# LoRA causal attention and a 64-expert, top-8 feed-forward

A Trainium2 kernel in raw Bass, and a series of changes to it. Each change is traced through the code, then its result is given.

The kernel projects tokens with LoRA-adjusted weights, runs causal attention over 8 groups of 4 heads, and sends each token through 8 of 64 experts. For each group, `pe` computes scores into a four-slot `MX` ring, `dve` reduces them to row maxima, and `put_row` moves the maxima by DMA from `m_row` into extra rows of `q_st`, so that the scores made for `act` to exponentiate already have them subtracted. Expert work runs over 192 tiles in rings of 6: `sp` loads tokens and weights, `pe`, `act` and `dve` compute, `act` fills `fy`, and `sp` stores it to `y_sorted`. `pool` then gathers rows of `y_sorted` for the final sum. Counting semaphores order the engines and DMAs: `mrow_in` counts the `put_row` DMAs, `y_out` the tile stores, `mx_full` and `mx_done` the maximum ring.

## The inputs

The reference program's inputs, by name, type and shape:

~~~text
L0_attn_x: float32 [2, 1024, 256]
L0_attn_lora_start_indices: int32 [4]
L0_attn_Wq: float32 [256, 256]
L0_attn_Aq: float32 [4, 16, 256]
L0_attn_Bq: float32 [4, 256, 16]
L0_attn_Wk: float32 [256, 256]
L0_attn_Ak: float32 [4, 16, 256]
L0_attn_Bk: float32 [4, 256, 16]
L0_attn_Wv: float32 [256, 256]
L0_attn_Av: float32 [4, 16, 256]
L0_attn_Bv: float32 [4, 256, 16]
L0_attn_Wo: float32 [256, 256]
L0_attn_Ao: float32 [4, 16, 256]
L0_attn_Bo: float32 [4, 256, 16]
L0_ffn_gate_w: float32 [64, 256]
L0_ffn_Wg: float32 [64, 96, 256]
L0_ffn_Wu: float32 [64, 96, 256]
L0_ffn_Wd: float32 [64, 256, 96]
~~~

## The kernel

This version passes the check below. Parts that the changes do not touch are left out, as marked.

~~~python
from contextlib import ExitStack
import numpy as np
import concourse.bass as bass
from concourse import mybir
F32, BF16, I32 = mybir.dt.float32, mybir.dt.bfloat16, mybir.dt.int32
ALU, ACT, AX = mybir.AluOpType, mybir.ActivationFunctionType, mybir.AxisListType.X
P = 128
BATCH, SEQ, D = 2, 1024, 256
H, DK = 16, 16
N_LORA, RANK = 4, 16
E, TOPK, INTER = 64, 8, 96
TOK = BATCH * SEQ
NT = TOK // P
DC = D // P
HG = 4
NG = BATCH * H // HG
HALF = DK // 2
PARTS = 3
Q_PART, K_PART = (0, 0, 0, 1, 1, 2), (0, 1, 2, 0, 1, 0)
SROWS = len(Q_PART) * DK
XROWS = SROWS + PARTS
CH = 512
NT_FFN = TOK * TOPK // P + E
GU = 2 * INTER
NEG = -1.0e30
EPS = 1e-5
STEPS = [(c, j) for c in range(2) for j in range(4 * (c + 1))]
EXP = [(c, j, h, max(0, P * j - CH * c)) for c, j in STEPS for h in range(HG)]
MAXU = [(t // 4, t, h, kc, min(CH, P * (t + 1) - CH * kc))
        for t in range(8) for h in range(HG) for kc in range(t // 4 + 1)]
ST_INC = 16 * (2 * len(Q_PART) + 1)
ROW_INC = 16 * HG
N_EXP, N_MAX, N_STEP = len(EXP), len(MAXU), len(STEPS)
N_MAX0 = sum(1 for m in MAXU if m[0] == 0)
MX_RING, EX_RING, P_RING = 4, 2, 3
MX_HEAD = N_MAX + 1
MX_BODY = N_MAX + 2
MROW1_AT = 6
MAX_FROM = 8
MAX_AT = [MAX_FROM + k * (N_EXP - MAX_FROM) // N_MAX for k in range(N_MAX)]
MROW0_AFTER = N_MAX0 + 4
def row_fill(c, g):
    if c == 1:
        return MX_HEAD + MX_BODY * g
    return MX_HEAD + MX_BODY * (g - 1) + 1 + MROW0_AFTER if g else N_MAX
RING = 6
def build(nc, x, lora, w_qkv, w_o, lora_a, lora_ao, lora_b, gate, w_gu, w_d, cos, sin, consts, rowc, out):
    ctx = ExitStack()
    with ctx:
        def sb(name, shape, dt=F32):
            return ctx.enter_context(nc.sbuf_tensor(name, shape, dt))
        def sem(name):
            return ctx.enter_context(nc.semaphore(name))
        def dram(name, shape, dt=F32):
            return nc.dram_tensor(name, shape, dt, kind="Internal").ap()
# ... lines 56 to 71 left out
        def cut(at, n, shape=None, dt=F32):
            v = arena[:, at:at + n]
            if dt != F32:
                v = v.bitcast(dt)
            return v if shape is None else v.rearrange(shape[0], **shape[1])
# ... lines 77 to 136 left out
        YG = 12
        rec = [cut(CH * r, CH) for r in range(2)]
        yg = [cut(1024 + 256 * r, 256) for r in range(YG)]
        ps = ctx.enter_context(nc.psum_tensor("ps", [P, 8, CH], F32))
        MX = [ps[:, k, :] for k in range(4)]
        EX = [ps[:, 4 + k, :] for k in range(2)]
        PV = [ps[:, 6 + c, :] for c in range(2)]
# ... lines 144 to 150 left out
        v_out = [sem(f"v_out{r}") for r in range(2)]
        qk_ps, rope_free, rot_ok, p1_ok = sem("qk_ps"), sem("rope_free"), sem("rot_ok"), sem("p1_ok")
        r_ok, p2_ok, p3_ok = sem("r_ok"), sem("p2_ok"), sem("p3_ok")
        parts_out = [sem(f"parts_out{r}") for r in range(2)]
        exp_in, exp_out, before_ok = sem("exp_in"), sem("exp_out"), sem("before_ok")
        rank_ps, tcol_ok, te_ps, route_ok = sem("rank_ps"), sem("tcol_ok"), sem("te_ps"), sem("route_ok")
        sorted_ok = sem("sorted_ok")
        minus_ok = sem("minus_ok")
        st_in = [sem(f"st_in{u}") for u in range(2)]
        mx_full, mx_done, ex_full, ex_done = sem("mx_full"), sem("mx_done"), sem("ex_full"), sem("ex_done")
        pv_done, pv_copied, m_ok, m_step = sem("pv_done"), sem("pv_copied"), sem("m_ok"), sem("m_step")
        mrow_in = [sem(f"mrow_in{c}") for c in range(2)]
        f_in = [sem(f"f_in{r}") for r in range(RING)]
        y_out = [sem(f"y_out{r}") for r in range(RING)]
        fxt_ps, fxt_ok, gu_ps, th_ok = sem("fxt_ps"), sem("fxt_ok"), sem("gu_ps"), sem("th_ok")
        fa_ok, z_ok, zt_ps, zt_ok = sem("fa_ok"), sem("z_ok"), sem("zt_ps"), sem("zt_ok")
        y_ps, y_ok = sem("y_ps"), sem("y_ok")
        yg_in = [sem(f"yg_in{r}") for r in range(YG)]
        den_ps, rec_ok, o_ok, pr_ps = sem("den_ps"), sem("rec_ok"), sem("o_ok"), sem("pr_ps")
        attn_ok, moe_step, out_done = sem("attn_ok"), sem("moe_step"), sem("out_done")
        QK = [(b, c, w) for b in range(BATCH) for c in range(2) for w in range(2)]
        block = ctx.enter_context(nc.Block())
        @block.sync
        def _(sp):
            def ffn_loads():
                sp.wait_ge(route_ok, 1)
                sp.wait_ge(sorted_ok, 16 * NT * TOPK)
                xv = x_sorted.rearrange("(t p) d -> t p d", p=P)
                yv = y_sorted.rearrange("(t p) d -> t p d", p=P)
                def load(t, r):
                    e = sp.value_load(tile_e[0:1, bass.ds(t, 1)], min_val=0, max_val=E - 1)
                    sp.dma_start(fx[r], xv[bass.ds(t, 1)].rearrange("a p d -> (a p) d")).then_inc(f_in[r], 16)
                    sp.dma_start(fw[r].rearrange("p c i -> p (c i)"), w_gu[bass.ds(e, 1)].rearrange("a p i -> (a p) i")).then_inc(f_in[r], 16)
                    sp.dma_start(fd[r][:, :], w_d[bass.ds(e, 1)].rearrange("a p i -> (a p) i")).then_inc(f_in[r], 16)
                def store(t, r):
                    sp.dma_start(yv[bass.ds(t, 1)].rearrange("a p d -> (a p) d"), fy[r]).then_inc(y_out[r], 16)
                for r in range(RING):
                    load(r, r)
                with sp.Fori(1, NT_FFN // RING) as i:
                    for r in range(RING):
                        t = i * RING + r
                        sp.wait_ge(y_ps, t - RING + 1)
                        load(t, r)
                        sp.wait_ge(y_ok, t - RING + 1)
                        store(t - RING, r)
                for r in range(RING):
                    t = NT_FFN - RING + r
                    sp.wait_ge(y_ok, t + 1)
                    store(t, r)
            xv = x.rearrange("(t p) d -> p t d", p=P)
            for k in range(4):
                sp.dma_start(xs[:, 4 * k:4 * k + 4, :], xv[:, 4 * k:4 * k + 4, :]).then_inc(x_in0[k], 16)
            sp.dma_start(cin[:, :, :], consts).then_inc(const_in, 16)
            sp.dma_start(iota_t[:, :], rowc).then_inc(const_in, 16)
            sp.dma_start(starts[:, :], lora.partition_broadcast(E)).then_inc(lora_in, 16)
            sp.dma_start(lb[0:E, :, :], lora_b).then_inc(lora_in, 16)
            sp.dma_start(la[0:E, :, :], lora_a).then_inc(lora_in, 16)
            sp.dma_start(lao[0:E, :, :], lora_ao).then_inc(lora_in, 16)
            sp.dma_start(w_in[:, :, :, :], w_qkv).then_inc(lora_in, 16)
            sp.dma_start(wo_in[:, :, :], w_o).then_inc(lora_in, 16)
            sp.dma_start(gw[:, :, :], gate).then_inc(lora_in, 16)
            sp.dma_start(cs, cos).then_inc(const_in, 16)
            sp.dma_start(sn, sin).then_inc(const_in, 16)
            sp.wait_ge(zero_ok, 1)
            per = NT_FFN * P // P
            fill = x_sorted.rearrange("(p r) d -> p r d", p=P)
            for k in range(per // 8):
                sp.dma_start(fill[:, 8 * k:8 * k + 8, :].rearrange("p r d -> p (r d)"), zeros).then_inc(filled, 16)
            for t in range(NT):
                sp.wait_ge(v_ok, t + 1)
                sp.dma_start(v_rows[t], vst[:, t % 2, :, :].rearrange("p h d -> p (h d)")).then_inc(v_out[t % 2], 16)
            for n, (b, c, w) in enumerate(QK):
                sp.wait_ge(p3_ok, n + 1)
                for k in range(PARTS):
                    for a in range(2):
                        dst = qk_parts[w, k, b * H:(b + 1) * H, a * HALF:(a + 1) * HALF, c * CH:(c + 1) * CH]
                        sp.dma_start(dst, pp[n % 2][k][:, a, :]).then_inc(parts_out[n % 2], 16)
            for r in range(2):
                sp.wait_ge(parts_out[r], 16 * 6 * 4)
                sp.wait_ge(v_out[r], 16 * 8)
            def load_group(g, u):
                for w, st, order in ((0, q_st, Q_PART), (1, k_st, K_PART)):
                    for s, part in enumerate(order):
                        src = qk_parts[w, part, bass.ds(g * HG, HG), :, :].rearrange("h r t -> r h t")
                        sp.dma_start(st[u][s * DK:(s + 1) * DK, :, :], src).then_inc(st_in[u], 16)
            def group(g, u, v_src):
                load_group(g, u)
                sp.dma_start(v_st[u][:, :, :, :].rearrange("p j h d -> p j (h d)"), v_src).then_inc(st_in[u], 16)
            def v_of(g):
                b, hg = divmod(g, 4)
                return v_rows[8 * b:8 * b + 8, :, hg * 128:(hg + 1) * 128].rearrange("t p w -> p t w")
            def put_row(c, g):
                sp.wait_ge(mx_done, row_fill(c, g) + 1)
                u = g % 2
                for h in range(HG):
                    sp.dma_start(q_st[u][SROWS:XROWS, h, c * CH:(c + 1) * CH],
                                 m_row[c][PARTS * h:PARTS * (h + 1), :]).then_inc(mrow_in[c], 16)
            group(0, 0, v_of(0))
            put_row(0, 0)
            for g in range(NG):
                if g + 1 < NG:
                    if g:
                        sp.wait_ge(pv_done, N_STEP * g + P_RING)
                    group(g + 1, (g + 1) % 2, v_of(g + 1))
                put_row(1, g)
                if g + 1 < NG:
                    put_row(0, g + 1)
                if g == NG - 3:
                    ffn_loads()
            ov = out.rearrange("(t p) d -> p t d", p=P)
            for t in range(NT):
                sp.wait_ge(moe_step, TOPK * (t + 1))
                sp.dma_start(ov[:, t, :], xs[:, t, :]).then_inc(out_done, 16)
            sp.wait_ge(out_done, 16 * NT)
        @block.gpsimd
        def _(pool):
            nc.gpsimd.memset(zeros, 0.0).then_inc(zero_ok, 1)
            nc.gpsimd.memset(vst[:, :, :, :], 1.0).then_inc(zero_ok, 1)
            for n in range(len(QK)):
                pool.wait_ge(p2_ok, n + 1)
                nc.gpsimd.tensor_tensor(pp[n % 2][2][:, :, :], rr[:, :, :], pp[n % 2][1][:, :, :],
                                        ALU.subtract).then_inc(p3_ok, 1)
            pool.wait_ge(route_ok, 1)
            pool.wait_ge(filled, 16 * (NT_FFN // 8))
            pool.wait_ge(xn_ok, NT)
            for t in range(NT):
                for k in range(TOPK):
                    nc.gpsimd.indirect_dma_start(
                        out=x_sorted, out_offset=bass.IndirectOffsetOnAxis(ap=slot_i[:, t, k:k + 1], axis=0),
                        in_=xn[:, t, :], in_offset=None).then_inc(sorted_ok, 16)
            for r in range(RING):
                pool.wait_ge(y_out[r], 16 * (NT_FFN // RING))
            for n in range(NT * TOPK):
                t, k = divmod(n, TOPK)
                if n >= YG:
                    pool.wait_ge(moe_step, n - YG + 1)
                nc.gpsimd.indirect_dma_start(
                    out=yg[n % YG], out_offset=None, in_=y_sorted,
                    in_offset=bass.IndirectOffsetOnAxis(ap=slot_i[:, t, k:k + 1], axis=0)).then_inc(yg_in[n % YG], 16)
        @block.scalar
        def _(act):
            act.wait_ge(var_ok, 1)
            nc.scalar.activation(rstd[:, 1, :], rstd[:, 0, :], ACT.Sqrt).then_inc(std_ok, 1)
            for n in range(NT // 2):
                act.wait_ge(xt_ps, n + 1)
                nc.scalar.activation(
                    xnT[:, :, 2 * P * n:2 * P * (n + 1)].rearrange("p c (a t) -> p a c t", a=2),
                    ps[:, n % 2, :].rearrange("p (a c t) -> p a c t", a=2, c=DC), ACT.Copy).then_inc(xt_ok, 1)
            act.wait_ge(zero_ok, 2)
            for t in range(NT):
                act.wait_ge(vl_ps, t + 1)
                if t >= 2:
                    act.wait_ge(v_out[t % 2], 16 * (t // 2))
                nc.scalar.activation(vst[:, t % 2, :, 0:DK],
                                     ps[:, t % 4, 0:D].rearrange("p (h d) -> p h d", h=H), ACT.Copy).then_inc(v_ok, 1)
            for n in range(len(QK)):
                act.wait_ge(rot_ok, n + 1)
                if n >= 2:
                    act.wait_ge(parts_out[n % 2], 16 * 6 * (n // 2))
                nc.scalar.activation(pp[n % 2][0][:, :, :], oo[:, :, :], ACT.Copy).then_inc(p1_ok, 1)
                act.wait_ge(r_ok, n + 1)
                nc.scalar.activation(pp[n % 2][1][:, :, :], rr[:, :, :], ACT.Copy).then_inc(p2_ok, 1)
            act.wait_ge(exp_in, 1)
            nc.scalar.activation(wts[:, :, :], tmp[:, :, :], ACT.Exp).then_inc(exp_out, 1)
            act.wait_ge(filled, 16 * (NT_FFN // 8))
            act.sem_inc(ex_done, EX_RING)
            act.sem_inc(pv_copied, 2)
            def group(g):
                for n, (c, j, h, off) in enumerate(EXP):
                    s = n // HG
                    act.wait_ge(ex_full, g * N_EXP + n + 1)
                    if n % HG == 0:
                        act.wait_ge(pv_done, g * N_STEP + s + 1)
                    nc.scalar.activation(probs[s % P_RING][:, h, off:CH], EX[n % EX_RING][:, off:CH], ACT.Exp,
                                         scale=0.25).then_inc(ex_done, 1)
                    if n == N_MAX0 + 6:
                        copy_pv(g, 0)
                copy_pv(g, 1)
            def copy_pv(g, c):
                act.wait_ge(pv_done, g * N_STEP + (4 if c == 0 else N_STEP) + P_RING)
                nc.scalar.activation(o_sb[:, bass.ds(g, 1), c * CH:(c + 1) * CH].rearrange("p a q -> p (a q)"),
                                     PV[c], ACT.Copy).then_inc(pv_copied, 1)
            with act.Fori(0, NG // 2 - 1) as i:
                for u in range(2):
                    group(i * 2 + u)
            def slot_work(s, k):
                static = isinstance(s, int)
                if not static or s < NT_FFN:
                    act.wait_ge(fxt_ps, s + 1)
                    if not static or s >= 2:
                        act.wait_ge(gu_ps, s - 1)
                    nc.scalar.activation(fxT[k % 2][:, :, :], ps[:, k % 2, 0:D].rearrange("p (c t) -> p c t", c=DC),
                                         ACT.Copy).then_inc(fxt_ok, 1)
                if not static or 1 <= s < NT_FFN + 1:
                    t = s - 1
                    act.wait_ge(gu_ps, t + 1)
                    if not static or t >= 2:
                        act.wait_ge(z_ok, t - 1)
                    nc.scalar.activation(fth[(k - 1) % 2][:, :], ps[:, 2 + (k - 1) % 2, 0:INTER], ACT.Tanh,
                                         scale=0.5).then_inc(th_ok, 1)
                if not static or 3 <= s < NT_FFN + 3:
                    t = s - 3
                    act.wait_ge(y_ps, t + 1)
                    if static and t >= RING:
                        act.wait_ge(y_out[t % RING], 16 * (t // RING))
                    elif not static:
                        act.wait_ge(y_out[(k - 3) % RING], (turn[0] - (k % RING < 3)) * 16)
                    nc.scalar.activation(fy[(k - 3) % RING], ps[:, 6 + (k - 3) % 2, 0:D], ACT.Copy).then_inc(y_ok, 1)
            turn = [0]
            for s in range(RING):
                slot_work(s, s)
            with act.Fori(1, NT_FFN // RING) as i:
                turn[0] = i
                for r in range(RING):
                    slot_work(i * RING + r, r + RING)
            for s in range(NT_FFN, NT_FFN + 3):
                slot_work(s, s)
            for g in (NG - 2, NG - 1):
                group(g)
        @block.tensor
        def _(pe):
            pe.wait_ge(const_ok, 1)
            for n in range(NT // 2):
                pe.wait_ge(xn_ok, 2 * n + 2)
                if n >= 2:
                    pe.wait_ge(xt_ok, n - 1)
                for a in range(2):
                    for c in range(DC):
                        at = (a * DC + c) * P
                        mm = nc.tensor.transpose(ps[:, n % 2, at:at + P], xn[:, 2 * n + a, c * P:(c + 1) * P], ident[:, :])
                mm.then_inc(xt_ps, 1)
            n = 0
            pe.wait_ge(lora_in, 16 * 7)
            for b in range(BATCH):
                pe.wait_ge(b_ok, b + 1)
                for w in range(5):
                    if n >= 2:
                        pe.wait_ge(w_ok, n - 1)
                    for c in range(2):
                        if w < 3:
                            lhsT, rhs = la[0:E, w, c * P:(c + 1) * P], lbs[0:E, b, w, :]
                        else:
                            lhsT, rhs = lao[0:E, 2 * (w - 3) + c, :], lbs[0:E, b, 3, :]
                        mm = nc.tensor.matmul(ps[:, 2 + n % 2, c * D:(c + 1) * D], lhsT, rhs, start=True, stop=True)
                    mm.then_inc(lora_ps, 1)
                    n += 1
            pe.wait_ge(xt_ok, NT // 2)
            pe.wait_ge(w_ok, 10)
            for t in range(NT):
                if t >= 4:
                    pe.wait_ge(v_ok, t - 3)
                    pe.wait_ge(logit_ok, t - 3)
                for c in range(DC):
                    nc.tensor.matmul(ps[:, t % 4, 0:D], xnT[:, c, t * P:(t + 1) * P], w_eff[:, t // 8, 2, c, :],
                                     start=(c == 0), stop=(c == DC - 1))
                for c in range(DC):
# ... lines 407 to 419 left out
            pe.wait_ge(before_ok, 1)
            for t in range(NT):
                at = ps[:, t // 8, (t % 8) * E:(t % 8 + 1) * E]
                nc.tensor.matmul(at, tri_b, chosen_b[:, t, :], start=True, stop=False)
                nc.tensor.matmul(at, ones_b, before_b[:, t, :], start=False, stop=True)
            nc.tensor.matmul(ps[:, 2, 0:E], ones_b, before_b[:, NT, :], start=True, stop=True).then_inc(rank_ps, 1)
            pe.wait_ge(tcol_ok, 1)
            nc.tensor.matmul(ps[0:1, 3, 0:NT_FFN], ones_b[0:E, 0:1], tcmp_b[0:E, 0:NT_FFN],
                             start=True, stop=True).then_inc(te_ps, 1)
            pe.wait_ge(route_ok, 1)
            pe.sem_inc(pv_done, P_RING)
            pe.wait_ge(minus_ok, 1)
            def max_unit(k, fill, slot_, u, wait):
                c, t, h, kc, w = MAXU[k]
                if wait:
                    pe.wait_ge(mx_done, fill - MX_RING + 1)
                o = MX[slot_ % MX_RING][:, 0:w]
                diag = kc == t // 4
                mm = nc.tensor.matmul(o, q_st[u][0:SROWS, h, t * P:(t + 1) * P], k_st[u][0:SROWS, h, kc * CH:kc * CH + w],
                                      start=True, stop=not diag)
                if diag:
                    mm = nc.tensor.matmul(o[:, w - P:w], ident_b[:, :], mask_qk[:, :], start=False, stop=True)
                mm.then_inc(mx_full, 1)
            def max_row(c, fill, slot_, n_ready, wait=True):
                pe.wait_ge(m_ok, n_ready)
                pe.wait_ge(mx_done, fill - MX_RING + 1)
                o = MX[slot_ % MX_RING].bitcast(BF16)
                for t in range(4):
                    mm = nc.tensor.transpose(o[0:12, t * P:(t + 1) * P], m_parts[c][:, t, :, :].rearrange("p h s -> p (h s)"),
                                             ident_b[:, :])
                mm.then_inc(mx_full, 1)
            def pv(g, s, u):
                c, j = STEPS[s]
                off = max(0, P * j - CH * c)
                pe.wait_ge(ex_done, g * N_EXP + HG * (s + 1) + EX_RING)
                if j == 0:
                    pe.wait_ge(pv_copied, g * 2 + c + 1)
                for h in range(HG):
                    mm = nc.tensor.matmul(PV[c][32 * h:32 * h + 32, off:CH], v_st[u][:, j, h, :],
                                          probs[s % P_RING][:, h, off:CH], start=(j == 0), stop=(j == 4 * c + 3),
                                          skip_group_check=True)
                mm.then_inc(pv_done, 1)
            def group(i, u, last=False):
                g = i * 2 + u
                fill = g * MX_BODY + MX_HEAD
                slot_ = MX_HEAD + MX_BODY * u
                k = 0
                for n, (c, j, h, off) in enumerate(EXP):
                    if n == 0:
                        pe.wait_ge(mrow_in[0], (g + 1) * ROW_INC)
                    if n == N_MAX0:
                        pe.wait_ge(mrow_in[1], (g + 1) * ROW_INC)
                    pe.wait_ge(ex_done, g * N_EXP + n + 1)
                    o = EX[n % EX_RING]
                    diag = P * j >= CH * c
                    mm = nc.tensor.matmul(o[:, off:CH], k_st[u][0:XROWS, h, j * P:(j + 1) * P],
                                          q_st[u][0:XROWS, h, c * CH + off:(c + 1) * CH], start=True, stop=not diag)
                    if diag:
                        mm = nc.tensor.matmul(o[:, off:off + P], ident_b[:, :], mask_kq[:, :], start=False, stop=True)
                    mm.then_inc(ex_full, 1)
                    if n == MROW1_AT:
                        max_row(1, fill, slot_, g * 2 + 2)
                        fill, slot_ = fill + 1, slot_ + 1
                    while not last and k < N_MAX and MAX_AT[k] == n:
                        if k == 0:
                            pe.wait_ge(st_in[1 - u], (i + 1 + u) * ST_INC)
                        if k == MROW0_AFTER:
                            max_row(0, fill, slot_, g * 2 + 3)
                            fill, slot_ = fill + 1, slot_ + 1
                        max_unit(k, fill, slot_, 1 - u, True)
                        fill, slot_, k = fill + 1, slot_ + 1, k + 1
                    if n % HG == HG - 1 and n >= HG:
                        pv(g, n // HG - 1, u)
                pv(g, N_STEP - 1, u)
            pe.wait_ge(st_in[0], ST_INC)
            fill = 0
            for k in range(N_MAX):
                max_unit(k, fill, fill, 0, fill >= MX_RING)
                fill += 1
                if k == N_MAX - 1:
                    max_row(0, fill, fill, 1)
                    fill += 1
            with pe.Fori(0, NG // 2 - 1) as i:
                for u in range(2):
                    group(i, u)
            def slot_work(s, k):
                static = isinstance(s, int)
                if not static or s < NT_FFN:
                    pe.wait_ge(f_in[k % RING], (turn[0] + 1) * 48)
                    if not static or s >= 2:
                        pe.wait_ge(fxt_ok, s - 1)
                    for c in range(DC):
                        mm = nc.tensor.transpose(ps[:, k % 2, c * P:(c + 1) * P], fx[k % RING][:, c * P:(c + 1) * P], ident[:, :])
                    mm.then_inc(fxt_ps, 1)
                if not static or 1 <= s < NT_FFN + 1:
                    t, kt = s - 1, k - 1
                    pe.wait_ge(fxt_ok, t + 1)
                    if not static or t >= 2:
                        pe.wait_ge(z_ok, t - 1)
                    for c in range(DC):
                        mm = nc.tensor.matmul(ps[:, 2 + kt % 2, 0:GU], fxT[kt % 2][:, c, :], fw[kt % RING][:, c, :],
# ... lines 521 to 528 left out
                if not static or 3 <= s < NT_FFN + 3:
# ... lines 530 to 533 left out
                    nc.tensor.matmul(ps[:, 6 + kt % 2, 0:D], fzT[kt % 2][:, :], fd[kt % RING][:, :],
                                     start=True, stop=True).then_inc(y_ps, 1)
            turn = [0]
            pe.wait_ge(mx_done, MX_HEAD + MX_BODY * (NG - 2))
            pe.wait_ge(pv_copied, 2 * (NG - 2) + 2)
            for s in range(RING):
                slot_work(s, s)
            with pe.Fori(1, NT_FFN // RING) as i:
                turn[0] = i
                for r in range(RING):
                    slot_work(i * RING + r, r + RING)
# ... lines 545 to 573 left out
        def _(dve):
            step = [0]
            def link(ins):
                step[0] += 1
                ins.then_inc(dve_step, 1)
                dve.wait_ge(dve_step, step[0])
# ... lines 580 to 675 left out
            first = small[:, 384:448]
            link(nc.vector.tensor_tensor(first, ends, nt, ALU.subtract))
            link(nc.vector.tensor_scalar(first, first, float(P), 1.0, ALU.mult, ALU.add))
            link(nc.vector.tensor_tensor(small[0:E, 448:512], ends[0:E, :], ident[0:E, 0:E], ALU.mult))
            link(nc.vector.tensor_reduce(small[0:E, 512:513], small[0:E, 448:512], AX, ALU.add))
            nc.vector.tensor_scalar(tcmp_b[0:E, 0:NT_FFN], iota_t[:, 0:NT_FFN], small[0:E, 512:513], None,
                                    ALU.is_ge).then_inc(tcol_ok, 1)
            for k in range(2):
                s = slot[:, 8 * k:8 * k + 8, :]
                link(nc.vector.tensor_tensor(s, ps[:, k, :].rearrange("p (t e) -> p t e", e=E),
                                             first.unsqueeze(1).broadcast_to([P, 8, E]), ALU.add))
            link(nc.vector.tensor_tensor(slot[:, :, :], slot[:, :, :], chosen[:, :, :], ALU.mult))
            for t in range(NT):
                ins = nc.vector.max(stop8[:, t, :], slot[:, t, :])
            link(ins)
            nc.vector.tensor_scalar(slot_i[:, :, :], stop8[:, :, :], -1.0, None, ALU.add)
            for k in range(TOPK):
                link(nc.vector.tensor_tensor(tmp[:, :, :], slot[:, :, :], stop8[:, :, k:k + 1].broadcast_to([P, NT, E]),
                                             ALU.is_equal))
                link(nc.vector.tensor_tensor(tmp[:, :, :], tmp[:, :, :], wts[:, :, :], ALU.mult))
                link(nc.vector.tensor_reduce(w_top[:, :, k:k + 1], tmp[:, :, :], AX, ALU.add))
            dve.wait_ge(te_ps, 1)
            nc.vector.tensor_scalar(tile_e[:, :], ps[0:1, 3, 0:NT_FFN], float(E - 1), None, ALU.min).then_inc(route_ok, 1)
            for u in range(2):
                ins = nc.vector.memset(k_st[u][SROWS:XROWS, :, :], -1.0)
            ins.then_inc(minus_ok, 1)
            steps = [0]
            def drain_max(k, fill, slot_):
                c, t, h, kc, w = MAXU[k]
                dve.wait_ge(mx_full, fill + 1)
                nc.vector.tensor_reduce(mx[c][kc][:, t % 4, h:h + 1], MX[slot_ % MX_RING][:, 0:w], AX,
                                        ALU.max).then_inc(mx_done, 1)
            def split_max(c, done, base_):
                dve.wait_ge(mx_done, done)
                mo = m_parts[c]
                if c == 0:
                    nc.vector.tensor_copy(m_all[:, :, :], mx[0][0][:, :, :]).then_inc(m_step, 1)
                else:
                    nc.vector.tensor_tensor(m_all[:, :, :], mx[1][0][:, :, :], mx[1][1][:, :, :], ALU.max).then_inc(m_step, 1)
                dve.wait_ge(m_step, base_ + 1)
                nc.vector.tensor_copy(mo[:, :, :, 0], m_all[:, :, :]).then_inc(m_step, 1)
                dve.wait_ge(m_step, base_ + 2)
                nc.vector.tensor_tensor(m_res[:, :, :], m_all[:, :, :], mo[:, :, :, 0], ALU.subtract).then_inc(m_step, 1)
                dve.wait_ge(m_step, base_ + 3)
                nc.vector.tensor_copy(mo[:, :, :, 1], m_res[:, :, :]).then_inc(m_step, 1)
                dve.wait_ge(m_step, base_ + 4)
                nc.vector.tensor_tensor(mo[:, :, :, 2], m_res[:, :, :], mo[:, :, :, 1], ALU.subtract).then_inc(m_ok, 1)
            def row(c, slot_, fill, g):
                dve.wait_ge(mx_full, fill + 1)
                dve.wait_ge(mrow_in[c], g * ROW_INC)
                nc.vector.tensor_copy(m_row[c][0:12, :], MX[slot_ % MX_RING].bitcast(BF16)[0:12, 0:CH])\
                    .then_inc(mx_done, 1)
            def group(g, u, last=False):
                fill = g * MX_BODY + MX_HEAD
                slot_ = MX_HEAD + MX_BODY * u
                row(1, slot_, fill, g)
                fill, slot_ = fill + 1, slot_ + 1
                if last:
                    return
                for k in range(N_MAX):
                    if k == MROW0_AFTER:
                        row(0, slot_, fill, g + 1)
                        fill, slot_ = fill + 1, slot_ + 1
                    drain_max(k, fill, slot_)
                    fill, slot_ = fill + 1, slot_ + 1
                    if k == N_MAX0 - 1:
                        split_max(0, fill, (g + 1) * 8)
                split_max(1, fill, (g + 1) * 8 + 4)
            fill = 0
            for k in range(N_MAX):
                drain_max(k, fill, fill)
                fill += 1
                if k == N_MAX0 - 1:
                    split_max(0, fill, 0)
            row(0, fill, fill, 0)
            fill += 1
            split_max(1, fill, 4)
            with dve.Fori(0, NG // 2 - 1) as i:
                for u in range(2):
                    group(i * 2 + u, u)
            def slot_work(s, k):
                static = isinstance(s, int)
                if not static or 1 <= s < NT_FFN + 1:
                    t, kt = s - 1, k - 1
                    gu = ps[:, 2 + kt % 2, :]
                    dve.wait_ge(th_ok, t + 1)
                    if not static or t >= 2:
                        dve.wait_ge(z_ok, t - 1)
                    nc.vector.scalar_tensor_tensor(out=fa[kt % 2], in0=fth[kt % 2][:, :], scalar=1.0, in1=gu[:, 0:INTER],
                                                   op0=ALU.add, op1=ALU.mult).then_inc(fa_ok, 1)
                    dve.wait_ge(fa_ok, t + 1)
                    if not static or t >= 2:
                        dve.wait_ge(zt_ps, t - 1)
                    nc.vector.tensor_tensor(fz[kt % 2][:, :], fa[kt % 2], gu[:, INTER:GU], ALU.mult).then_inc(z_ok, 1)
                if not static or 2 <= s < NT_FFN + 2:
                    t, kt = s - 2, k - 2
                    dve.wait_ge(zt_ps, t + 1)
                    if not static or t >= 2:
                        dve.wait_ge(y_ps, t - 1)
# ... lines 775 to 804 left out
def kernel(L0_attn_x, L0_attn_lora_start_indices, L0_attn_Wq, L0_attn_Aq, L0_attn_Bq, L0_attn_Wk, L0_attn_Ak,
# ... lines 806 to 830 left out
    cos, sin = np.tile(np.cos(ang), (H, 1)), np.tile(np.sin(ang), (H, 1))
# ... lines 832 to 847 left out
    args = {k: nc.dram_tensor(k, v.shape, mybir.dt.from_np(v.dtype), kind="ExternalInput").ap()
            for k, v in arrays.items()}
    out = nc.dram_tensor("out", (TOK, D), F32, kind="ExternalOutput").ap()
# ... lines 851 to 854 left out
~~~

## The check

Each version is built for the chip and then run in the instruction-level simulator with its race detector on. The run must end, and the outputs must be finite and agree with the reference within bounds. A version can fail by a data race (a PSUM bank conflict among them), a semaphore race, a deadlock, NaN or inf, wrong values, a read of memory that it has not written, or a refusal by the build. The simulator fills memory that was never written with NaN and refuses most reads of bytes that still belong to an earlier tile.

## Change 1, to the kernel above

This one passes the check and is taken as given; a later change starts from it.

~~~diff
--- before.py
+++ after.py
@@ -197,6 +197,8 @@
                     t = NT_FFN - RING + r
                     sp.wait_ge(y_ok, t + 1)
                     store(t, r)
+            for s in mrow_in + y_out:
+                sp.sem_inc(s, 16)
             xv = x.rearrange("(t p) d -> p t d", p=P)
             for k in range(4):
                 sp.dma_start(xs[:, 4 * k:4 * k + 4, :], xv[:, 4 * k:4 * k + 4, :]).then_inc(x_in0[k], 16)
@@ -279,7 +281,7 @@
                         out=x_sorted, out_offset=bass.IndirectOffsetOnAxis(ap=slot_i[:, t, k:k + 1], axis=0),
                         in_=xn[:, t, :], in_offset=None).then_inc(sorted_ok, 16)
             for r in range(RING):
-                pool.wait_ge(y_out[r], 16 * (NT_FFN // RING))
+                pool.wait_ge(y_out[r], 16 * (NT_FFN // RING) + 16)
             for n in range(NT * TOPK):
                 t, k = divmod(n, TOPK)
                 if n >= YG:
@@ -352,9 +354,9 @@
                     t = s - 3
                     act.wait_ge(y_ps, t + 1)
                     if static and t >= RING:
-                        act.wait_ge(y_out[t % RING], 16 * (t // RING))
+                        act.wait_ge(y_out[t % RING], 16 * (t // RING) + 16)
                     elif not static:
-                        act.wait_ge(y_out[(k - 3) % RING], (turn[0] - (k % RING < 3)) * 16)
+                        act.wait_ge(y_out[(k - 3) % RING], (turn[0] - (k % RING < 3)) * 16 + 16)
                     nc.scalar.activation(fy[(k - 3) % RING], ps[:, 6 + (k - 3) % 2, 0:D], ACT.Copy).then_inc(y_ok, 1)
             turn = [0]
             for s in range(RING):
@@ -466,9 +468,9 @@
                 k = 0
                 for n, (c, j, h, off) in enumerate(EXP):
                     if n == 0:
-                        pe.wait_ge(mrow_in[0], (g + 1) * ROW_INC)
+                        pe.wait_ge(mrow_in[0], (g + 1) * ROW_INC + 16)
                     if n == N_MAX0:
-                        pe.wait_ge(mrow_in[1], (g + 1) * ROW_INC)
+                        pe.wait_ge(mrow_in[1], (g + 1) * ROW_INC + 16)
                     pe.wait_ge(ex_done, g * N_EXP + n + 1)
                     o = EX[n % EX_RING]
                     diag = P * j >= CH * c
@@ -722,7 +724,7 @@
                 nc.vector.tensor_tensor(mo[:, :, :, 2], m_res[:, :, :], mo[:, :, :, 1], ALU.subtract).then_inc(m_ok, 1)
             def row(c, slot_, fill, g):
                 dve.wait_ge(mx_full, fill + 1)
-                dve.wait_ge(mrow_in[c], g * ROW_INC)
+                dve.wait_ge(mrow_in[c], g * ROW_INC + 16)
                 nc.vector.tensor_copy(m_row[c][0:12, :], MX[slot_ % MX_RING].bitcast(BF16)[0:12, 0:CH])\
                     .then_inc(mx_done, 1)
             def group(g, u, last=False):
~~~

## Change 2, to the kernel above

~~~diff
--- before.py
+++ after.py
@@ -197,6 +197,8 @@
                     t = NT_FFN - RING + r
                     sp.wait_ge(y_ok, t + 1)
                     store(t, r)
+            for s in mrow_in + y_out:
+                sp.sem_inc(s, 16)
             xv = x.rearrange("(t p) d -> p t d", p=P)
             for k in range(4):
                 sp.dma_start(xs[:, 4 * k:4 * k + 4, :], xv[:, 4 * k:4 * k + 4, :]).then_inc(x_in0[k], 16)
~~~

The change has `sp` add 16 to every `mrow_in` and `y_out` semaphore at its start, and leaves all waits on them as they were. Two things are to be checked: whether `pe.wait_ge(mrow_in[c], (g + 1) * ROW_INC)` implies that all four `put_row` DMAs into `q_st` have landed, and whether the `y_out` waits in `act` and `pool` imply that the stores they stand for have landed.

`put_row(0, 0)` issues one DMA for each of 4 heads, each adding 16, all in flight together on `mrow_in[0]`. With `sp.sem_inc(s, 16)` the semaphore runs from 16 to 80. At g = 0, `pe.wait_ge(mrow_in[0], (g + 1) * ROW_INC)` asks for 64, which is 16 + 48, three DMAs' worth. Nothing orders the four among themselves, and an intermediate value does not tell which bytes have landed. Different sets of three can meet the wait. The matmul then reads `q_st[u][0:XROWS, h, c * CH + off:(c + 1) * CH]` for a head whose maximum rows may be missing. This is a semaphore race.

`y_out[r]` is short by the same 16. At tile 191 `act` awaits 16 * 31 = 496, met by 30 stores although 31 earlier ones read `fy[5]`; `pool` awaits 512, met by 31 of 32. Those waits lie in or after the expert work, which `pe` and `act` reach only after their attention loop. The first `group` of that loop holds the failing wait.

Verdict: it fails with a semaphore race.

Result: the version failed with a semaphore race.

~~~text
SemaphoreRace: PE (I-6877) waits for semaphore $152 mrow_in0 >= 64, which can be met by SP (I-206) (incremented it to 32), SP (I-207) (incremented it to 48), SP (I-208) (incremented it to 64) and also by SP (I-207) (incremented it to 48), SP (I-208) (incremented it to 64), SP (I-209) (incremented it to 80): on hardware the wait may pass after either.
~~~

## Change 3, on top of change 1

~~~diff
--- before.py
+++ after.py
@@ -724,7 +724,7 @@
                 nc.vector.tensor_tensor(mo[:, :, :, 2], m_res[:, :, :], mo[:, :, :, 1], ALU.subtract).then_inc(m_ok, 1)
             def row(c, slot_, fill, g):
                 dve.wait_ge(mx_full, fill + 1)
-                dve.wait_ge(mrow_in[c], g * ROW_INC + 16)
+                dve.wait_ge(mrow_in[c], g * ROW_INC)
                 nc.vector.tensor_copy(m_row[c][0:12, :], MX[slot_ % MX_RING].bitcast(BF16)[0:12, 0:CH])\
                     .then_inc(mx_done, 1)
             def group(g, u, last=False):
~~~

The change lowers the wait on `mrow_in[c]` in `row` to `g * ROW_INC`, while `sp` still adds 16 to that semaphore at its start. Two things are to be checked: whether all four earlier `put_row` DMAs have finished reading `m_row[c]` when `tensor_copy` overwrites it, and whether the `mx_full` count that `row` awaits implies that `pe` has passed its `mrow_in[c]` wait for those DMAs.

When `row` is called with g, the g earlier groups of four DMAs bring `mrow_in[c]` to 16 + 64 * g. `row` asks for 64 * g, which could hold with 16 of the DMAs' increments still missing. Taken alone, that wait does not prove the reads of `m_row[c]` finished.

Before it stands `dve.wait_ge(mx_full, fill + 1)`. `pe` and `dve` advance `fill` in one order from `g * MX_BODY + MX_HEAD`, so this count is the matching `max_row`; the Trainium skill's tensor page says matmuls start and complete in program order. For c = 1, `max_row` runs at n = 6 of group g, after group g - 1 passed its n = 16 wait for 64 * g + 16. For c = 0, `row(0, slot_, fill, g + 1)` matches the `max_row` at n = `MAX_AT[20]` = 24 of group g, after that group's n = 0 wait for 64 * (g + 1) + 16. Those are full counts, so every earlier DMA has read `m_row[c]` before the copy. Calls with g = 0 have no earlier DMA.

Verdict: it passes the check.

Result: the version passed the check.

## Change 4, to the kernel above

~~~diff
--- before.py
+++ after.py
@@ -197,6 +197,8 @@
                     t = NT_FFN - RING + r
                     sp.wait_ge(y_ok, t + 1)
                     store(t, r)
+            for s in mrow_in + y_out:
+                sp.sem_inc(s, 16)
             xv = x.rearrange("(t p) d -> p t d", p=P)
             for k in range(4):
                 sp.dma_start(xs[:, 4 * k:4 * k + 4, :], xv[:, 4 * k:4 * k + 4, :]).then_inc(x_in0[k], 16)
@@ -466,9 +468,9 @@
                 k = 0
                 for n, (c, j, h, off) in enumerate(EXP):
                     if n == 0:
-                        pe.wait_ge(mrow_in[0], (g + 1) * ROW_INC)
+                        pe.wait_ge(mrow_in[0], (g + 1) * ROW_INC + 16)
                     if n == N_MAX0:
-                        pe.wait_ge(mrow_in[1], (g + 1) * ROW_INC)
+                        pe.wait_ge(mrow_in[1], (g + 1) * ROW_INC + 16)
                     pe.wait_ge(ex_done, g * N_EXP + n + 1)
                     o = EX[n % EX_RING]
                     diag = P * j >= CH * c
~~~

The change has `sp` add 16 to every `mrow_in` and `y_out` semaphore at its start, and raises by 16 only the `mrow_in` waits in `pe`. Two things are to be checked: whether the `y_out` waits in `act` and `pool` imply that the stores from `fy` into `y_sorted` have finished, and whether the earlier `put_row` DMAs have finished reading `m_row[c]` when `row` overwrites it.

For tile t >= 6, `act` overwrites `fy[t % 6]`, which the store of tile t - 6 reads. That store is number t // 6 on its semaphore and now completes at 16 + 16 * (t // 6), yet `act` awaits only 16 * (t // 6). In the `Fori` loop the write also follows the `f_in` wait of `pe` for tile t + 3, loaded behind that store on the same queue and 16 engines; the Trainium skill's DMA page says a later completion there means earlier reading is done. Tile 191 has no such cover: the last load, of tile 191, is issued just before the store of tile 185. `act` passes at 496 = 16 + 30 * 16, while that 31st store completes at 512. `fy[5]` can be overwritten while still being read, a data race.

`pool` awaits 512, also one store short, so its gathers are not covered either. `row` awaits `g * ROW_INC`, yet its `mx_full` count follows the raised `pe` wait for 64 * g + 16, so reads of `m_row[c]` are finished.

Verdict: it fails with a data race.

Result: the version failed with a data race.

~~~text
RaceCondition: Single-core race (core 0)
WRITE(arena) without proper synchronization with prior op READ(arena) that updates y_out5 to 512, but this WRITE only waited on y_out5 >= 496. The prior op is SDMA packets on HWDGE queue of SP (qSPDynamicHW) engines 0,1,2,3,4,5,6,7,8,9,10,11,12,13,14,15 (#1007 on engine 0).
Prior Instruction I-713 :  SP DMACopy out=[dt.float32@y_sorted_set:R[SP_tmp_711][[256, 128], [1, 256]], R64[SP_bcreg1_lo:SP_bcreg1_hi]] in=[dt.float32@arena_set+26624:[[30720, 128], [1, 256]], R64[SP_bcreg1_lo:SP_bcreg1_hi]] queue=qSPDynamicHW mode=Copy oob_is_err=True cce_op=AluOpType.bypass single_packet=False ant_dge_precooked=True  update:S[y_out5]+=16
[cut]
~~~
